# A change to a kernel

A Trainium2 kernel in raw Bass. Each change is traced through the code before it is run; then its result is given, and at the end why.

## The inputs

From the reference program:

~~~python
kernel_name = 'mk_recurrent_d1_jaxref_r8_1e2448'
~~~

The reference program's inputs, by name, type and shape:

~~~text
L0_attn_hidden_states: float32 [2, 512, 512]
L0_attn_in_proj_w: float32 [18560, 512]
L0_attn_conv_w: float32 [10240, 1, 4]
L0_attn_conv_b: float32 [10240]
L0_attn_dt_bias: float32 [128]
L0_attn_D: float32 [128]
L0_attn_norm_w: float32 [8192]
L0_attn_out_proj_w: float32 [512, 8192]
L0_ffn_w1: int32 [5504, 64]
L0_ffn_s1: float32 [11008]
L0_ffn_w2: int32 [5504, 64]
L0_ffn_s2: float32 [11008]
L0_ffn_w3: int32 [5504, 64]
L0_ffn_s3: float32 [11008]
~~~

## The kernel

This version passes the check below. Parts that the changes do not touch are left out, as marked.

~~~python
from contextlib import ExitStack
import concourse.bass as bass
from concourse import mybir
ALU = mybir.AluOpType
ACT = mybir.ActivationFunctionType
F32 = mybir.dt.float32
R32 = mybir.dt.float32r
I32 = mybir.dt.int32
P = 128
SEQS, SEQ, DIM = 2, 512, 512
KT = DIM // P
HEADS, HD = 128, 64
GROUPS, CHUNK = 8, 128
INTER = HEADS * HD
GCH = INTER // GROUPS
HALF = GCH // 2
GH = HEADS // GROUPS
NC = SEQ // CHUNK
TT = SEQS * SEQ // P
CONVS = GCH // P + 2
TILES = GCH // P
BODIES = SEQS * GROUPS
NQ = 4
Q_DT, Q_DEC, Q_CS, Q_CD = range(NQ)
EPS = 1e-5
DT_MIN, DT_MAX = 0.001, 100.0
HIDDEN = 1376
MT = HIDDEN // P
MREST = HIDDEN - MT * P
LM_BUFS = 4
SH = 4
Q_BUFS = (2, 1, 1)
LN_TILES = [(0, 2), (2, 4), (4, 8)]
X_POS = [0, 2, 4, 5, 6, 7, 8, 9]
BC_POS = [1, 3]
class Body:
    def __init__(self, n, seq, group):
        self.n, self.seq, self.group = n, seq, group
    def plus(self, d):
        m = self.seq + d
        if m == self.seq:
            return self
        return Body(self.n + d, m % SEQS, self.group + m // SEQS if m // SEQS else self.group)
    def exists(self):
        return not isinstance(self.n, int) or 0 <= self.n < BODIES
    def is_number(self, n):
        return isinstance(self.n, int) and self.n == n
def at(body, k, d):
    k += d
    return body.plus(k // TILES), k % TILES
def wait(eng, sem, count):
    if isinstance(count, int) and count <= 0:
        return
    eng.wait_ge(sem, count)
FILL, DRAIN = Body(-1, 1, -1), Body(BODIES, 0, GROUPS)
# ... lines 56 to 65 left out
def paired(n):
    return TILES // 2 <= n < TILES * (BODIES - 1) + TILES // 2
def group_exists(group):
    return not isinstance(group, int) or 0 <= group < GROUPS
def gate_piece(body, k):
    if body.seq == 1 and k >= 2:
        group, pos = body.group + 1, k - 2
    elif body.seq == 0 and k < 2:
        group, pos = body.group, k + 6
    else:
        return []
    return [(group, pos)] if group_exists(group) else []
def out_piece(body, k):
    return [(body.group, k)] if body.seq == 0 and body.exists() else []
def bc_piece(body, k):
    nx = body.plus(1)
    first = 3 if nx.seq else 2
    return [(nx, 1 if k == 4 else 0)] if k in (first, 4) and nx.exists() else []
def split_mm(pe, dst, terms):
    for i, (a_hi, a_lo, b_hi, b_lo) in enumerate(terms):
        pe.matmul(dst, a_hi, b_hi, start=(i == 0), stop=False)
        pe.matmul(dst, a_hi, b_lo, start=False, stop=False)
        mm = pe.matmul(dst, a_lo, b_hi, start=False, stop=(i == len(terms) - 1))
    return mm
def by_head(ap):
    return ap.rearrange("p (c j d) -> p c j d", j=2, d=HD)
def per_token(hp, q, k, chunks):
    return (hp[:, q, k, :].rearrange("p (j c) -> p c j", j=2)[:, 0:chunks, :].unsqueeze(3)
            .broadcast_to((P, chunks, 2, HD)))
def build(nc, x, w_conv, w_gate, w_out, w_dt, conv_p, norm_p, head_p, consts, w1q, w1s, w3q, w3s,
# ... lines 96 to 98 left out
    cs_d = nc.dram_tensor("cs_d", (SEQS, HEADS, SEQ), F32).ap()
    e_d = nc.dram_tensor("e_d", (SEQS, HEADS, SEQ), F32).ap()
    hp_d = nc.dram_tensor("hp_d", (SEQS, P, NQ, GROUPS, TILES, 2 * NC), F32).ap()
    mamba_d = nc.dram_tensor("mamba_d", (TT, P, DIM), F32).ap()
    with ExitStack() as ctx:
        def sem(name):
            return ctx.enter_context(nc.semaphore(name))
        def alloc(stack, name, shape, dt=F32):
            return stack.enter_context(nc.sbuf_tensor(name, [P] + shape, dt))
# ... lines 108 to 181 left out
        bank = [ctx.enter_context(nc.psum_tensor(f"bank{i}", [P, 512], F32)) for i in range(8)]
# ... lines 183 to 201 left out
        pa = sem("pa")
        pd = sem("pd")
        dt_done, wg_done = sem("dt_done"), sem("wg_done")
        qt_tr = sem("qt_tr")
# ... lines 206 to 235 left out
        min_done, exp_done, sc_done = sem("min_done"), sem("exp_done"), sem("sc_done")
# ... lines 237 to 261 left out
        def sums(body):
            return ps_x if body.is_number(BODIES - 1) else ps_g
        half = [slice(NC * b, NC * (b + 1)) for b in range(SEQS)]
        def token_steps(eng, b):
            eng.wait_ge(pa, (N_SOFT + N_EXPS) * b + N_SOFT)
            eng.wait_ge(pd, N_PD * b + 1)
            eng.tensor_tensor(qt[Q_DT][:, half[b], :], qt[Q_DT][:, half[b], :], ecs[:, half[b], :],
                              ALU.add).then_inc(dt_done, 1)
            eng.wait_ge(dt_done, 3 * b + 1)
            eng.tensor_scalar(qt[Q_DT][:, half[b], :], qt[Q_DT][:, half[b], :], DT_MIN, DT_MAX, ALU.max,
                              ALU.min).then_inc(dt_done, 1)
            eng.wait_ge(dt_done, 3 * b + 2)
            eng.tensor_scalar(qt[Q_CD][:, half[b], :], qt[Q_DT][:, half[b], :], heads[:, 2:3], None,
                              ALU.mult).then_inc(dt_done, 1)
        block = ctx.enter_context(nc.Block())
        N_SOFT = 3
        N_EXPS = NC + 1
        N_PD = 1 + NC
        def gate_raw_tile(group, pos):
            return [raw_g[:, :], raw_o[:, :], gate[:, 2, :], gate[:, 3, :]][pos] if group == 0 and pos < 4 else raw_g[:, :]
        def wait_gate_piece(eng, group, pos):
            if group == 0 and pos < 4:
                eng.wait_ge(gate0_in[pos], 16)
            else:
                eng.wait_ge(rawg_in, 16 * (8 * group + pos - 3))
        def bc_tile(body, i):
            return b_t[:, :] if i == 0 else c_t[:, body.seq, :]
        def bc_raw(body):
            if body.n == 0:
                return lm[3][:, 0:NC, :].rearrange("p c l -> p (c l)")
            return raw_g[:, :] if body.seq else raw_o[:, :]
        def sq_tile(kp):
            return sq_sum[:, :] if kp == 0 else gate[:, kp % 4, :]
        def gate_bank(body, k):
            return ps_g if body.exists() else (ps_y if k == 6 else ps_x)
        def wait_hp(eng, body):
            if body.n == 0:
                eng.wait_ge(hp0_ev, NQ)
            else:
                eng.wait_ge(hp_in[body.seq], 16 * (body.group + body.seq))
        def store_out(sp, t):
            sp.wait_ge(r2_done, t + 1)
            h = col_parts(t)[0]
            sp.dma_start(out_t[t][:, h], fh[:, t % 2, h]).then_inc(o_out[t % 2], 16)
# ... lines 306 to 309 left out
            def load_hp(body):
                wait(sp, st_done, TILES * (body.n - 1))
                sp.dma_start(hp[body.seq][:, :, :, :], hp_d[body.seq, :, :, body.group]).then_inc(hp_in[body.seq], 16)
# ... lines 313 to 369 left out
            def load_x(kx):
                wait(sp, wlo_x, kx - 1)
                sp.dma_start(raw_x[:, kx % 2, :], w_conv[0, X_POS[kx]]).then_inc(rawx_in[kx % 2], 16)
            def load_gate(pos):
                if pos < 4:
                    sp.dma_start(gate_raw_tile(0, pos), w_gate[0, pos]).then_inc(gate0_in[pos], 16)
                else:
                    sp.wait_ge(wlo_g, 1 if pos == 4 else pos)
                    sp.dma_start(raw_g[:, :], w_gate[0, pos]).then_inc(rawg_in, 16)
# ... lines 379 to 397 left out
            def load_up(m, k, m_rows, parts=(0, 1)):
                for i in parts:
                    wq, ws = ((w1q, w1s), (w3q, w3s))[i]
                    kb = k % Q_BUFS[i]
                    wait(sp, flo_done[i], m + 1 - Q_BUFS[i])
                    v = [up_cols(t, m_rows) for t in (q_raw[i][kb], q_s[i][kb])]
                    sp.dma_start(v[0], wq[:, :, bass.ds(m * P, m_rows)]).then_inc(q_in[i][kb], 16)
                    sp.dma_start(v[1], ws[:, :, bass.ds(m * P, m_rows)]).then_inc(q_in[i][kb], 16)
            def load_down(m, m_rows):
                wait(sp, flo_done[2], m)
                sp.dma_start(q_raw[2][0][0:m_rows, :], w2q[bass.ds(m * P, m_rows), :]).then_inc(q_in[2][0], 16)
                sp.dma_start(q_s[2][0][0:m_rows, :], w2s[bass.ds(m * P, m_rows), :]).then_inc(q_in[2][0], 16)
            def ahead(s):
                if s == 4:
                    sp.wait_ge(xp_done, TILES * BODIES)
                    load_up(0, 0, P)
                if s == 5:
                    load_up(1, 1, P, (0,))
                    load_down(0, P)
                if s == 7:
                    load_up(1, 1, P, (1,))
# ... lines 419 to 422 left out
            def load_q(m, k, rows):
                load_up(m, k, rows)
                load_down(m - 1, P)
# ... lines 426 to 441 left out
        def _(pe):
            def fp32_chunks(dst, lhs, rhs, chunks):
                for c in chunks:
                    mm = pe.matmul(dst[:, c * P:(c + 1) * P], lhs(c), rhs(c), start=True, stop=True)
                return mm
            def project_bc(bd, i):
                pe.wait_ge(wlo_b, 2 * bd.n + i + 1)
                t = slice(bd.seq * SEQ, (bd.seq + 1) * SEQ)
                split_mm(pe, ps_g[:, :], [
                    (conv_hi[2][:, q, :], conv_lo[2][:, q, :], xn_hi[:, q, t], xn_lo[:, q, t])
                    for q in range(KT)]).then_inc(bp_done, 1)
            def y_off(body, k):
                n = TILES * body.n + k
                pv, kp = at(body, k, -1)
                if pv.exists():
                    pe.wait_ge(st_done, n)
                    pe.wait_ge(y1_done, n - 1 if paired(n) and k % 2 else n)
                    fp32_chunks(ps_y, lambda c: state[:, c - 1, :], lambda c: c_t[:, pv.seq, c * P:(c + 1) * P],
                                range(1, NC)).then_inc(yo_done, 1)
# ... lines 461 to 470 left out
            def diag(n, dst):
                pe.wait_ge(xdt_done, n + 1)
                pe.wait_ge(sc_done, n + 1)
                for c in range(NC):
                    for j in range(2):
                        mm = pe.matmul(dst[HD * j:HD * j + HD, c * P:(c + 1) * P],
                                       xdt[n % 2][:, c * P + HD * j:c * P + HD * j + HD],
                                       lm[n % LM_BUFS][:, NC * j + c, :], start=True, stop=True)
                mm.then_inc(yd_done, 1)
            def two_diags(body, k):
                n = TILES * body.n + k
                pe.wait_ge(t0_done, n)
                diag(n - 1, ps_y)
                pe.wait_ge(xw_done, n + 1)
                diag(n, ps_x)
            def y_diag(body, k):
                n = TILES * body.n + k
                if body.exists():
                    if n == 0:
                        pe.wait_ge(pa, N_SOFT + N_EXPS + 1)
                        pe.wait_ge(pd, N_PD + 1)
                    wait(pe, t0_done, n)
                    diag(n, ps_y)
                    state_mm(body, k)
# ... lines 495 to 586 left out
            def turn_x(body, k):
                n = TILES * body.n + k
                bd, k1 = at(body, k, 1)
                if bd.exists():
                    pe.wait_ge(xs_done, TILES * bd.n + k1 + 1)
                    wait(pe, st_done, n + 1)
                    for c in range(NC):
                        mm = pe.transpose(ps_x[:, c * P:(c + 1) * P], xt[:, k1 % 4, c * P:(c + 1) * P], ident[:, :])
                    mm.then_inc(tx_done, 1)
            def step(body, k):
                y_off(body, k)
                conv(body, k)
                if paired(TILES * body.n + k) and k % 2 == 0:
                    state_mm(body, k)
                    gate_mm(body, k)
                    out_mm(body, k)
                elif paired(TILES * body.n + k):
                    two_diags(body, k)
                    gate_mm(body, k)
                    state_mm(body, k)
                    out_mm(body, k)
                elif body.is_number(BODIES - 1) and k == 5:
                    gate_mm(body, k)
                    y_diag(body, k)
                    out_mm(body, k)
                elif body.is_number(BODIES - 1) and k in (6, 7):
                    out_mm(body, k)
                    y_diag(body, k)
# ... lines 615 to 618 left out
                    up(0, 0, P, 0, k - 6)
                elif body.is_number(0) and k == 2:
                    y_diag(body, k)
                    gate_mm(body, k)
                elif body.is_number(0) and k == 3:
                    second_values()
                    y_diag(body, k)
# ... lines 626 to 635 left out
            def turn(t):
                pe.wait_ge(xn_done, t + 1)
                wait(pe, xnlo_done, t - 3)
                for k in range(KT):
                    mm = pe.transpose(bank[4 + t % 4][:, k * P:(k + 1) * P], x_in[:, t, k * P:(k + 1) * P], ident[:, :])
                mm.then_inc(xnt_done, 1)
# ... lines 642 to 651 left out
            def turn_q(b):
                for q in range(NQ):
                    for c in range(NC):
                        mm = pe.transpose(qt_bank[q][:, c * P:(c + 1) * P], qt[q][:, NC * b + c, :], ident[:, :])
                    mm.then_inc(qt_tr, 1)
            def second_values():
                pe.wait_ge(wg_done, 4)
                pe.wait_ge(qt_ev, NQ)
                turn_q(1)
# ... lines 661 to 668 left out
            pe.wait_ge(pa, 1)
            pe.wait_ge(pd, 1)
            conv(FILL, 5)
            for t in range(NC, TT):
# ... lines 673 to 709 left out
            def tile(m, k, rows):
                for b in range(SEQS):
                    for i in range(2):
                        up(m, k, rows, b, i)
# ... lines 714 to 732 left out
        def _(act):
            def round_x(body, k):
                bd, kx = at(body, k, 4)
                if bd.exists():
                    m = TILES * bd.n + kx
                    act.wait_ge(rawx_in[kx % 2], 16 * (TILES // 2 * bd.n + kx // 2 + 1))
                    wait(act, xp_done, m - 1)
                    act.activation(conv_hi[kx % 2][:, :, :], raw_x[:, kx % 2, :].rearrange("p (k j) -> p k j", k=KT),
                                   ACT.Copy).then_inc(whi_x, 1)
# ... lines 742 to 753 left out
            def round_bc(body, k):
                for bd, i in bc_piece(body, k):
                    act.wait_ge(rawb_in, 16 * (2 * bd.n + i + 1))
                    wait(act, bp_done, 2 * bd.n + i)
                    act.activation(conv_hi[2][:, :, :], bc_raw(bd).rearrange("p (k j) -> p k j", k=KT),
                                   ACT.Copy).then_inc(whi_b, 1)
            def round_gate(body, k):
                for group, pos in gate_piece(body, k):
                    wait_gate_piece(act, group, pos)
                    wait(act, gate_done, 2 * TILES * (group - 1) + TILES + (4 if pos < 4 else 8))
                    act.activation(gate_hi[pos // 4][:, pos % 4, :], raw_g[:, :], ACT.Copy).then_inc(whi_g, 1)
# ... lines 765 to 781 left out
            def weights(body, k):
                round_x(body, k)
                raw_bc(body, k)
                round_bc(body, k)
                round_gate(body, k)
                round_out(body, k)
# ... lines 788 to 798 left out
            def silu_gate(bd, kg):
                m = TILES * bd.n + kg
                act.wait_ge(gev_done, m + 1)
                act.activation(gate[:, kg % 4, :], gate[:, kg % 4, :], ACT.Silu).then_inc(gs_done, 1)
            def silu_x(bd, kx):
                m = TILES * bd.n + kx
                act.wait_ge(taps_x, 3 * m + 3)
                wait(act, y1_done, m - 3)
                act.activation(xt[:, kx % 4, :], z[:, kx % 2, :], ACT.Silu).then_inc(xs_done, 1)
# ... lines 808 to 816 left out
            def silu_bc(nx, i):
                act.wait_ge(taps_b, 3 * (2 * nx.n + i) + 3)
                act.activation(bc_tile(nx, i), bc_tile(nx, i), ACT.Silu).then_inc(bs_done, 1)
# ... lines 820 to 839 left out
            def late_silu(body, k):
                bd, kx = at(body, k, 3)
                if bd.exists():
                    silu_x(bd, kx)
            def work_b(body, k):
                raw_x_conv(body, k)
                rest(body, k)
# ... lines 847 to 868 left out
            def step(body, k):
                work_a(body, k)
                weights(body, k)
                work_b(body, k)
            def round_xn(b):
                for t in range(NC * b, NC * b + NC):
                    act.wait_ge(xnt_done, t + 1)
                    act.activation(xn_hi[:, :, t * P:(t + 1) * P],
                                   bank[4 + t % 4][:, :].rearrange("p (k j) -> p k j", k=KT), ACT.Copy
                                   ).then_inc(xnhi_done, 1)
            def softplus(b, src):
                soft_exp(b, src)
                soft_ln(b)
# ... lines 882 to 890 left out
            def soft_ln(b):
                act.wait_ge(pa, (N_SOFT + N_EXPS) * b + 2)
                act.activation(ecs[:, half[b], :], soft[:, half[b], :], ACT.Ln, bias=1.0).then_inc(pa, 1)
            def send_sums(b):
                act.wait_ge(pd, N_PD * (b + 1))
                act.dma_start(cs_d[b].rearrange("h (c l) -> h c l", c=NC), qt[Q_CS][:, half[b], :]).then_inc(cs_out[b], 16)
            def decays(b):
                act.activation(ecs[:, half[b], :], qt[Q_CS][:, half[b], :], ACT.Exp).then_inc(pa, 1)
                for c in range(NC * b, NC * b + NC):
                    act.activation(qt[Q_DEC][:, c, :], qt[Q_CS][:, c, :], ACT.Exp, bias=qt[Q_CS][:, c, CHUNK - 1:CHUNK],
                                   scale=-1.0).then_inc(pa, 1)
                act.wait_ge(pa, (N_SOFT + N_EXPS) * b + N_SOFT + 1)
                act.dma_start(e_d[b].rearrange("h (c l) -> h c l", c=NC), ecs[:, half[b], :]).then_inc(e_out[b], 16)
            def stage_hp(b):
                if b:
                    act.wait_ge(hp_out, 16 * b)
                for q in (Q_CS, Q_CD):
                    act.wait_ge(qt_tr, NQ * b + q + 1)
                    act.activation(stage[:, q, :, :, :].rearrange("p g k (j c) -> p c (g k) j", c=NC),
                                   qt_bank[q][:, :].rearrange("p (c u j) -> p c u j", c=NC, j=2),
                                   ACT.Copy, scale=-1.0 if q == Q_CS else 1.0).then_inc(qt_ev, 1)
            def first_hp():
                for q in range(NQ):
                    act.wait_ge(qt_tr, q + 1)
                    act.activation(hp[0][:, q, :, :].rearrange("p k (j c) -> p c k j", c=NC),
                                   qt_bank[q][:, :].rearrange("p (c g k j) -> p g c k j", c=NC, g=GROUPS, j=2)[:, 0],
                                   ACT.Copy, scale=-1.0 if q == Q_CS else 1.0).then_inc(hp0_ev, 1)
            act.dma_start(ident[:, :], consts[0]).then_inc(ident_in, 16)
            act.wait_ge(x_in_s[NC - 1], 16)
            act.dma_start(heads[:, :], head_p).then_inc(small_in, 16)
            act.dma_start(cw_all[:, :, :, :], conv_p).then_inc(small_in, 16)
            act.dma_start(mask[:, :], consts[1]).then_inc(small_in, 16)
            act.dma_start(nw_all[:, :, :], norm_p).then_inc(small_in, 16)
            act.wait_ge(wdt_in, 16)
            act.activation(wdt_hi[:, :, :], wdt_raw[:, :, :], ACT.Copy).then_inc(wdt_s, 1)
            round_xn(0)
            round_bc(FILL, 2)
            round_x(FILL, 4)
            round_x(FILL, 5)
            softplus(0, ps_a)
            raw_bc(FILL, 4)
            round_bc(FILL, 4)
            raw_x_conv(FILL, 5)
            round_x(FILL, 6)
            send_sums(0)
            round_xn(1)
            decays(0)
            act.wait_ge(dmm_done, 1)
            for j in range(2):
                o = slice(HD * j, HD * j + HD)
                act.activation(dc_all[o, :, :], ps_x[o, o].rearrange("p (g k) -> p g k", g=GROUPS), ACT.Copy
                               ).then_inc(dc_done, 1)
            raw_bc(FILL, 5)
            silu_bc(Body(0, 0, 0), 0)
            raw_x_conv(FILL, 6)
            first_hp()
            silu_bc(Body(0, 0, 0), 1)
            silu_x(Body(0, 0, 0), 0)
            silu_x(Body(0, 0, 0), 1)
            gate_raw(FILL, 6)
            round_x(FILL, 7)
            work_a(FILL, 7)
            raw_x_conv(FILL, 7)
            gate_raw(FILL, 7)
            stage_hp(0)
            soft_exp(1, ps_y)
            def send_hp(k):
                for b in range(SEQS):
                    if k == 2 * b + 1:
                        act.wait_ge(qt_ev, NQ * (b + 1))
                        act.dma_start(hp_d[b], stage[:, :, :, :, :]).then_inc(hp_out, 16)
            def first_steps(body, k):
                if k in (1, 2):
                    raw_x_conv(body, k)
                    round_x(body, k)
                if k == 2:
                    send_sums(1)
                    decays(1)
                if k == 3:
                    stage_hp(1)
                else:
                    work_a(body, k)
                if k in (0, 3):
                    raw_x_conv(body, k)
                    round_x(body, k)
                if k == 0:
                    soft_ln(1)
                if k == 3:
                    work_a(body, k)
                round_bc(body, k)
                round_gate(body, k)
                round_out(body, k)
                rest(body, k)
                send_hp(k)
            def step(body, k):
                if body.n == 0 and k < 4:
                    first_steps(body, k)
                else:
                    work_a(body, k)
                    weights(body, k)
                    work_b(body, k)
            def unpack(m, k, h, rows, parts):
                for i in parts:
                    act.wait_ge(val_done[i], m + 1)
                    if i < 2:
                        wait(act, up_done, 2 * m - 2)
                        act.activation(up_hi[i][k][:, :, 0:rows],
                                       up_cols(q_s[i][k % Q_BUFS[i]], rows),
                                       ACT.Copy).then_inc(fhi_done[i], 1)
                    else:
                        act.activation(w2_hi[0:rows, m, :], q_s[i][0][0:rows, :], ACT.Copy).then_inc(fhi_done[i], 1)
            def ahead(s):
                if s == 5:
                    act.wait_ge(bs_done, 2 * BODIES)
                    act.wait_ge(wlo_g, 8 * GROUPS)
                    act.wait_ge(wlo_o, TILES * GROUPS)
                if s in (5, 6):
                    unpack(0, 0, 0, P, UP[s - 5:s - 4])
            def drain(k):
                if k == 1:
                    unpack(1, 1, 0, P, UP)
            over_bodies(act, step, ahead, drain=drain)
            act.wait_ge(acc_done, NC * BODIES)
            unpack(0, 0, 0, P, DOWN)
            def silus_up(m, k, rows):
                for b in range(SEQS):
                    act.wait_ge(up_done, 2 * m + b + 1)
                    wait(act, fm_done, 2 * m + b - 1)
                    act.activation(fa[0:rows, b, :], bank[4 * k + 2 * b][0:rows, :], ACT.Silu).then_inc(fs_done, 1)
            def hidden(m, k, rows):
                for b in range(SEQS):
                    act.wait_ge(fm_done, 2 * m + b + 1)
                    act.activation(h_hi[0:rows, m, b * SEQ:(b + 1) * SEQ], fh[0:rows, b, :],
                                   ACT.Copy).then_inc(hhi_done, 1)
            staggered(act, unpack, hidden, silus_up)
            for t in range(TT):
                for i, h in enumerate(col_parts(t)):
                    act.wait_ge(dn_done, t + i + 1)
                    if t == 0:
                        act.wait_ge(hlo_done, 2 * (MT + 1))
                    wait(act, o_out[t % 2], 16 * (t // 2))
                    src = bank[4 + t % 4] if i == 0 else bank[0]
                    act.activation(fh[:, t % 2, h], src[:, h], ACT.Silu).then_inc(g_done, 1)
            act.wait_ge(r2_done, TT + 1)
            act.dma_start(out_t[TT - 1][:, DIM // 2:DIM], fh[:, (TT - 1) % 2, DIM // 2:DIM]).then_inc(o_out[(TT - 1) % 2], 16)
        @block.vector
        def _(dve):
            def taps(bd, pos, dst, src, ready, done, i):
                dve.wait_ge(ready, i + 1)
                for d in range(1, 4):
                    if d > 1:
                        dve.wait_ge(done, 3 * i + d - 1)
                    dve.scalar_tensor_tensor(dst[:, d:SEQ], src[:, 0:SEQ - d], cw_all[:, bd.group, pos, 3 - d:4 - d],
                                             dst[:, d:SEQ], ALU.mult, ALU.add).then_inc(done, 1)
            def mask_gm(body, k):
                n = TILES * body.n + k
                nx = body.plus(1)
                if k == 7 and nx.exists():
                    dve.wait_ge(gm_mm, nx.n + 1)
                    wait(dve, sc_done, n + 1)
                    dve.tensor_tensor(gm[:, :, :], ps_g[:, :].rearrange("p (c l) -> p c l", c=NC),
                                      mask[:, :].unsqueeze(1).broadcast_to((P, NC, CHUNK)), ALU.mult
                                      ).then_inc(gm_done, 1)
            def smallest(body, k):
                bd, kr = at(body, k, 2)
                if bd.exists():
                    m = TILES * bd.n + kr
                    if kr == 0:
                        wait_hp(dve, bd)
                    dve.wait_ge(row_in[m % LM_BUFS], 16 * (m // LM_BUFS + 1))
                    dve.scalar_tensor_tensor(lm[m % LM_BUFS][:, :, :],
                                             hp[bd.seq][:, Q_CS, kr, :].unsqueeze(2).broadcast_to((P, 2 * NC, CHUNK)),
                                             -1.0, lm[m % LM_BUFS][:, :, :], ALU.mult, ALU.min).then_inc(min_done, 1)
            def scores(body, k):
                bd, k1 = at(body, k, 1)
                if bd.exists():
                    m = TILES * bd.n + k1
                    dve.wait_ge(exp_done, m + 1)
                    if k1 == 0:
                        dve.wait_ge(gm_done, bd.n + 1)
                    lm_c = lm[m % LM_BUFS][:, :, :].rearrange("p (j c) l -> p j (c l)", j=2)
                    dve.scalar_tensor_tensor(lm_c, lm_c, 1.0, gm[:, :, :].rearrange("p c l -> p (c l)").unsqueeze(1)
                                             .broadcast_to((P, 2, SEQ)), ALU.mult, ALU.mult).then_inc(sc_done, 1)
            def step(body, k):
                n = TILES * body.n + k
                nx = body.plus(1)
                pv, kp = at(body, k, -1)
                before = body.plus(-1)
                if k == 1 and before.exists():
                    dve.wait_ge(ss_mm, before.n + 1)
                    wait(dve, rv_done, before.n)
                    if body.exists():
                        dve.tensor_reduce(tok_sum[:, :], sums(before)[:, :].rearrange("p (c j) -> p c j", c=NC),
                                          mybir.AxisListType.X, ALU.add).then_inc(red_done, 1)
                        dve.wait_ge(red_done, before.n + 1)
                    dve.tensor_scalar(rstd_sum[:, :], tok_sum[:, :] if body.exists() else sums(before)[:, 0:NC], EPS,
                                      None, ALU.add).then_inc(rs_done, 1)
                if body.exists():
                    dve.wait_ge(tx_done, n + 1)
                    if k == 0:
                        wait_hp(dve, body)
                    wait(dve, yd_done, n - 1)
                    dve.tensor_tensor(by_head(xdt[n % 2][:, :]), by_head(ps_x[:, :]),
                                      per_token(hp[body.seq], Q_DT, k, NC), ALU.mult).then_inc(xdt_done, 1)
                    wait(dve, st_mm, n)
                    dve.tensor_tensor(by_head(xw[:, :]), by_head(ps_x[:, 0:(NC - 1) * P]),
                                      per_token(hp[body.seq], Q_DEC, k, NC - 1), ALU.mult).then_inc(xw_done, 1)
                if pv.exists():
                    dve.wait_ge(yo_done, n)
                    dve.wait_ge(ec_in[kp % 2], 32 * (TILES // 2 * pv.n + kp // 2 + 1))
                    dve.tensor_tensor(ec[kp % 2][:, :], ps_y[:, P:NC * P], ec[kp % 2][:, :], ALU.mult
                                      ).then_inc(t0_done, 1)
                if k == 0 and body.exists():
                    dve.wait_ge(bt_mm, body.n + 1)
                    wait(dve, st_mm, n)
                    dve.tensor_copy(b_tok[:, :, :], ps_g[:, :].rearrange("p (c n) -> p c n", c=NC)
                                    ).then_inc(bt_done, 1)
                mask_gm(body, k)
                if k in (4, 5) and nx.exists():
                    taps(nx, BC_POS[k - 4], bc_tile(nx, k - 4), ps_g, tap0_b, taps_b, 2 * nx.n + k - 4)
                if k == 2 and before.exists():
                    dve.wait_ge(rv_done, before.n + 1)
                    dve.wait_ge(o_done, TILES * (before.n + 1))
                    dve.wait_ge(zero_done, 1)
                    wait(dve, acc_done, NC * before.n)
                    for c in range(NC):
                        t = NC * before.seq + c
                        dve.scalar_tensor_tensor(acc[:, t, :], ps_o[c][:, :], rstd[:, c:c + 1], acc[:, t, :],
                                                 ALU.mult, ALU.add).then_inc(acc_done, 1)
                if n == 1:
                    token_steps(dve, 1)
                elif n == 2:
                    smallest(body, 1)
                elif n == 3:
                    stage_hp(1)
                    smallest(body, 2)
                    smallest(body, 3)
                else:
                    smallest(body, k)
                crowded = (k == 2 and before.exists()) or (k in (4, 5) and nx.exists()) or n in (1, 2, 3)
                if not crowded:
                    scores(body, k)
                def inner(ky, src):
                    m = TILES * body.n + ky
                    dve.wait_ge(yd_done, m + 1)
                    wait(dve, lo_done, m - 1)
                    wait(dve, sq_done, m - 1)
                    dve.scalar_tensor_tensor(yt[:, ky % 2, :], xt[:, ky % 4, :], dc_all[:, body.group, ky:ky + 1],
                                             src[:, :], ALU.mult, ALU.add).then_inc(y1_done, 1)
                def taps_x_conv():
                    bd, kx = at(body, k, 3)
                    if bd.exists():
                        taps(bd, X_POS[kx], z[:, kx % 2, :], ps_a, tap0_x, taps_x, TILES * bd.n + kx)
                if body.exists() and not paired(n):
                    inner(k, ps_y)
                elif paired(n) and k % 2:
                    inner(k - 1, ps_y)
                    inner(k, ps_x)
                    taps_x_conv()
                if body.exists():
                    dve.wait_ge(st_mm, n + 1)
                    wait(dve, yo_done, n)
                    dve.tensor_copy(state[:, 0, :], ps_x[:, 0:P]).then_inc(st0_done, 1)
                    for c in range(1, NC - 1):
                        dve.wait_ge((st0_done, st1_done)[c - 1], n + 1 if c == 1 else 2 * n + 2)
                        for j in range(2):
                            o = slice(HD * j, HD * j + HD)
                            ins = dve.scalar_tensor_tensor(
                                state[:, c, o], state[:, c - 1, o], hp[body.seq][:, Q_CD, k, NC * j + c:NC * j + c + 1],
                                ps_x[:, c * P + HD * j:c * P + HD * j + HD], ALU.mult, ALU.add)
                            if c == 1:
                                ins.then_inc(st1_done, 1)
                    ins.then_inc(st_done, 1)
                if not (paired(n) and k % 2):
                    taps_x_conv()
                if n == 1:
                    cumulate(1)
                if crowded:
                    scores(body, k)
            def moments(g):
                for t in range(*LN_TILES[g]):
                    dve.wait_ge(x_in_s[t], 16)
                    dve.bn_stats(bn[:, t, :], x_in[:, t, :]).then_inc(bn_done, 1)
            def combine(g):
                first, end = LN_TILES[g]
                for t in range(first, end):
                    dve.wait_ge(bn_done, first + t + 1)
                    dve.bn_aggr(mv[:, t, :], bn[:, t, :]).then_inc(bn_done, 1)
            def norm(g):
                dve.wait_ge(lnr_done, 2 * g + 2)
                for t in range(*LN_TILES[g]):
                    dve.tensor_scalar(x_in[:, t, :], x_in[:, t, :], mv[:, t, 0:1], ln_r[:, t:t + 1], ALU.subtract,
                                      ALU.mult).then_inc(xn_done, 1)
            def low_xn(b):
                for t in range(NC * b, NC * b + NC):
                    dve.wait_ge(xnhi_done, t + 1)
                    o = slice(t * P, (t + 1) * P)
                    dve.tensor_tensor(xn_lo[:, :, o], bank[4 + t % 4][:, :].rearrange("p (k j) -> p k j", k=KT),
                                      xn_hi[:, :, o].bitcast(F32), ALU.subtract).then_inc(xnlo_done, 1)
            def relu_dt(b, src):
                dve.wait_ge(pa, (N_SOFT + N_EXPS) * b + 1)
                dve.tensor_scalar(qt[Q_DT][:, half[b], :].rearrange("p c l -> p (c l)"), src[:, :],
                                  heads[:, 0:1], 0.0, ALU.add, ALU.max).then_inc(pd, 1)
            def cumulate(b):
                dve.wait_ge(dt_done, 3 * (b + 1))
                for c in range(NC * b, NC * b + NC):
                    dve.tensor_tensor_scan(qt[Q_CS][:, c, :], ones[:, :], qt[Q_CD][:, c, :], 0.0, ALU.mult,
                                           ALU.add).then_inc(pd, 1)
            def stage_hp(b):
                if b:
                    dve.wait_ge(hp_out, 16 * b)
                for q in (Q_DT, Q_DEC):
                    dve.wait_ge(qt_tr, NQ * b + q + 1)
                    if b == 0:
                        dve.wait_ge(hp0_ev, q + 1)
                    dve.tensor_copy(stage[:, q, :, :, :].rearrange("p g k (j c) -> p c (g k) j", c=NC),
                                    qt_bank[q][:, :].rearrange("p (c u j) -> p c u j", c=NC, j=2)).then_inc(qt_ev, 1)
            first = Body(0, 0, 0)
            moments(0)
            combine(0)
            moments(1)
            norm(0)
            combine(1)
            norm(1)
            dve.wait_ge(wdt_s, 1)
            dve.tensor_tensor(wdt_lo[:, :, :], wdt_raw[:, :, :], wdt_hi[:, :, :].bitcast(F32),
                              ALU.subtract).then_inc(wdtlo_s, 1)
            low_xn(0)
            moments(2)
            combine(2)
            dve.wait_ge(small_in, 16 * 4)
            dve.wait_ge(ident_in, 16)
            dve.memset(ones[:, :], 1.0)
            dve.tensor_copy(d_row[:, :], heads[:, 1:2].broadcast_to((P, P))).then_inc(pick_done, 1)
            for j in range(2):
                dve.tensor_copy(pick[:, j, :], ident[:, :].rearrange("p (t j) -> p j t", j=2)[:, j, :]
                                ).then_inc(pick_done, 1)
            relu_dt(0, ps_a)
            norm(2)
            token_steps(dve, 0)
            cumulate(0)
            taps(first, BC_POS[0], bc_tile(first, 0), ps_g, tap0_b, taps_b, 0)
            taps(first, X_POS[0], z[:, 0, :], ps_a, tap0_x, taps_x, 0)
            low_xn(1)
            taps(first, BC_POS[1], bc_tile(first, 1), ps_g, tap0_b, taps_b, 1)
            taps(first, X_POS[1], z[:, 1, :], ps_a, tap0_x, taps_x, 1)
            smallest(FILL, 6)
            mask_gm(FILL, 7)
            stage_hp(0)
            scores(FILL, 7)
            taps(first, X_POS[2], z[:, 0, :], ps_a, tap0_x, taps_x, 2)
            smallest(FILL, 7)
            relu_dt(1, ps_y)
            dve.wait_ge(dc_done, 2)
            def unpack(m, k, h, rows, parts):
                for i in parts:
                    if isinstance(m, int) and m == 0:
                        dve.wait_ge(sh_in, 16)
                    if i < 2:
                        kb = k % Q_BUFS[i]
                        dve.wait_ge(q_in[i][kb], 32 * (h + 1) if Q_BUFS[i] > 1 else 32 * (m + 1))
                        q, sc = up_cols(q_raw[i][kb], rows), up_cols(q_s[i][k % Q_BUFS[i]], rows)
                        dve.tensor_scalar(q, q, sh[:, 0, 0:1], sh[:, 1, 0:1], ALU.logical_shift_left,
                                          ALU.arith_shift_right).then_inc(nib_done[i], 1)
                        dve.wait_ge(nib_done[i], m + 1)
                        dve.scalar_tensor_tensor(sc, q, 1.0, sc, ALU.mult, ALU.mult).then_inc(val_done[i], 1)
                    else:
                        dve.wait_ge(q_in[i][0], 32 * (m + 1))
                        for c in range(SH):
                            q = q_raw[i][0][0:rows, :].rearrange("p (j c) -> p c j", c=SH)[:, c, :]
                            dve.tensor_scalar(q, q, sh[0:rows, 0, c:c + 1], sh[0:rows, 1, c:c + 1],
                                              ALU.logical_shift_left, ALU.arith_shift_right).then_inc(nib_done[i], 1)
                        dve.wait_ge(nib_done[i], SH * m + SH)
                        dve.scalar_tensor_tensor(q_s[i][0][0:rows, :], q_raw[i][0][0:rows, :], 1.0,
                                                 q_s[i][0][0:rows, :], ALU.mult, ALU.mult).then_inc(val_done[i], 1)
            def ahead(s):
                if s in (5, 6):
                    unpack(0, 0, 0, P, UP[s - 5:s - 4])
            def drain(k):
                if k == 1:
                    unpack(1, 1, 0, P, UP)
            over_bodies(dve, step, ahead, drain=drain)
            unpack(0, 0, 0, P, DOWN)
            def hidden(m, k, rows):
                for b in range(SEQS):
                    dve.wait_ge(fs_done, 2 * m + b + 1)
                    wait(dve, hlo_done, 2 * m + b - 1)
                    dve.tensor_tensor(fh[0:rows, b, :], bank[4 * k + 2 * b + 1][0:rows, :], fa[0:rows, b, :],
                                      ALU.mult).then_inc(fm_done, 1)
            staggered(dve, unpack, hidden)
            for t in range(TT):
                for i, h in enumerate(col_parts(t)):
                    dve.wait_ge(g_done, t + i + 1)
                    dve.wait_ge(s_in[t % 2], 32 * (t // 2 + 1))
                    dve.tensor_tensor(fh[:, t % 2, h], fh[:, t % 2, h], fa[:, t % 2, h], ALU.mult).then_inc(r1_done, 1)
                    dve.wait_ge(r1_done, t + i + 1)
                    dve.scalar_tensor_tensor(fh[:, t % 2, h], fh[:, t % 2, h], 1.0, q_s[t % 2][0][:, h], ALU.mult,
                                             ALU.add).then_inc(r2_done, 1)
        @block.gpsimd
        def _(pool):
            pool.memset(neg_half[:, :], -0.5).then_inc(init_p, 1)
            pool.memset(one[:, :], 1.0).then_inc(init_p, 1)
            def deviation(g):
                t = slice(*LN_TILES[g])
                pool.wait_ge(bn_done, 2 * LN_TILES[g][1])
                pool.tensor_scalar(ln_r[:, t], mv[:, t, 1], EPS, None, ALU.add).then_inc(lnr_done, 1)
                if g == 0:
                    pool.wait_ge(init_p, 1)
                pool.wait_ge(lnr_done, 2 * g + 1)
                pool.tensor_tensor(ln_r[:, t], ln_r[:, t], neg_half[:, t], ALU.pow).then_inc(lnr_done, 1)
            def weigh(b):
                pool.wait_ge(pa, (N_SOFT + N_EXPS) * (b + 1))
                pool.wait_ge(pd, N_PD * (b + 1))
                pool.tensor_tensor(qt[Q_DEC][:, half[b], :], qt[Q_DEC][:, half[b], :], qt[Q_DT][:, half[b], :],
                                   ALU.mult).then_inc(wg_done, 1)
                pool.tensor_copy(qt[Q_CD][:, half[b], :],
                                 ecs[:, half[b], CHUNK - 1:CHUNK].broadcast_to((P, NC, CHUNK))).then_inc(wg_done, 1)
            def low_x(kx):
                pool.wait_ge(whi_x, kx + 1)
                pool.tensor_tensor(conv_lo[kx % 2][:, :, :], raw_x[:, kx % 2, :].rearrange("p (k j) -> p k j", k=KT),
                                   conv_hi[kx % 2][:, :, :].bitcast(F32), ALU.subtract).then_inc(wlo_x, 1)
            def low_bc(i):
                pool.wait_ge(whi_b, i + 1)
                pool.tensor_tensor(conv_lo[2][:, :, :], bc_raw(Body(0, 0, 0)).rearrange("p (k j) -> p k j", k=KT),
                                   conv_hi[2][:, :, :].bitcast(F32), ALU.subtract).then_inc(wlo_b, 1)
            def split_gate(pos):
                wait_gate_piece(pool, 0, pos)
                pool.tensor_copy(gate_hi[pos // 4][:, pos % 4, :], gate_raw_tile(0, pos)).then_inc(whi_g, 1)
                pool.wait_ge(whi_g, pos + 1)
                pool.tensor_tensor(gate_lo[pos // 4][:, pos % 4, :], gate_raw_tile(0, pos),
                                   gate_hi[pos // 4][:, pos % 4, :].bitcast(F32), ALU.subtract).then_inc(wlo_g, 1)
            def low_y(body, k):
                n = TILES * body.n + k
                kp = at(body, k, -1)[1]
                pool.wait_ge(hi_done, n)
                wait(pool, o_done, n - 2)
                pool.tensor_tensor(y_lo[:, kp % 2, :], yt[:, kp % 2, :], y_hi[:, kp % 2, :].bitcast(F32),
                                   ALU.subtract).then_inc(lo_done, 1)
            def step(body, k):
                n = TILES * body.n + k
                pv, kp = at(body, k, -1)
                before = body.plus(-1)
                if k == 1 and before.exists():
                    pool.wait_ge(rs_done, before.n + 1)
                    wait(pool, acc_done, NC * before.n)
                    pool.tensor_tensor(rstd[:, :], rstd_sum[:, :], neg_half[:, 0:NC], ALU.pow).then_inc(rv_done, 1)
                chain_late = paired(n) and k % 2
                def gated():
                    pool.wait_ge(t0_done, n)
                    pool.wait_ge(y1_done, n)
                    pool.tensor_tensor(yt[:, kp % 2, P:SEQ], yt[:, kp % 2, P:SEQ], ec[kp % 2][:, :], ALU.add
                                       ).then_inc(add_done, 1)
                    pool.wait_ge(gs_done, n)
                    pool.wait_ge(add_done, n)
                    pool.tensor_tensor(yt[:, kp % 2, :], yt[:, kp % 2, :], gate[:, kp % 4, :], ALU.mult
                                       ).then_inc(yg_done, 1)
                def sum_sq():
                    pool.wait_ge(sq_done, n)
                    wait(pool, sqa_done, (TILES - 1) * pv.n + kp - 1)
                    pool.tensor_tensor(sq_sum[:, :], sq_sum[:, :], sq_tile(kp), ALU.add).then_inc(sqa_done, 1)
                if pv.exists() and not chain_late:
                    gated()
                bd, kx = at(body, k, 4)
                if bd.exists():
                    pool.wait_ge(whi_x, TILES * bd.n + kx + 1)
                    pool.tensor_tensor(conv_lo[kx % 2][:, :, :],
                                       raw_x[:, kx % 2, :].rearrange("p (k j) -> p k j", k=KT),
                                       conv_hi[kx % 2][:, :, :].bitcast(F32), ALU.subtract).then_inc(wlo_x, 1)
                if paired(n) and k == 0:
                    sum_sq()
                if n == 2:
                    weigh(1)
                for bd, i in bc_piece(body, k):
                    pool.wait_ge(whi_b, 2 * bd.n + i + 1)
                    pool.tensor_tensor(conv_lo[2][:, :, :], bc_raw(bd).rearrange("p (k j) -> p k j", k=KT),
                                       conv_hi[2][:, :, :].bitcast(F32), ALU.subtract).then_inc(wlo_b, 1)
                if n == 1:
                    pool.wait_ge(pd, SEQS * N_PD)
                for group, pos in gate_piece(body, k):
                    pool.wait_ge(whi_g, 8 * group + pos + 1)
                    pool.tensor_tensor(gate_lo[pos // 4][:, pos % 4, :], raw_g[:, :],
                                       gate_hi[pos // 4][:, pos % 4, :].bitcast(F32), ALU.subtract).then_inc(wlo_g, 1)
                for group, pos in out_piece(body, k):
                    pool.wait_ge(whi_o, TILES * group + pos + 1)
                    pool.tensor_tensor(wout_lo[pos // 4][:, pos % 4, :], raw_o[:, :],
                                       wout_hi[pos // 4][:, pos % 4, :].bitcast(F32), ALU.subtract).then_inc(wlo_o, 1)
                if chain_late:
                    gated()
                low_first = (body.is_number(BODIES - 1) and k >= 5) or body.is_number(BODIES) or chain_late
                if low_first and pv.exists():
                    low_y(body, k)
                if pv.exists() and kp > 0 and body.exists() and not (paired(n) and k == 0):
                    sum_sq()
                if pv.exists() and not low_first:
                    low_y(body, k)
                if k == 6 and body.is_number(0):
                    pool.wait_ge(hp_out, 16 * SEQS)
                    pool.wait_ge(qt_tr, NQ * SEQS)
                    pool.memset(acc[:, :, :], 0.0).then_inc(zero_done, 1)
            deviation(0)
            deviation(1)
            split_gate(0)
            low_bc(0)
            low_x(0)
            deviation(2)
            pool.wait_ge(pd, N_PD)
            low_bc(1)
            low_x(1)
            split_gate(1)
            split_gate(2)
            weigh(0)
            split_gate(3)
            low_x(2)
            split_gate(4)
            low_x(3)
            split_gate(5)
            def unpack(m, k, h, rows, parts):
                for i in parts:
                    pool.wait_ge(fhi_done[i], m + 1)
                    if i < 2:
                        pool.tensor_tensor(up_lo[i][k][:, :, 0:rows], up_cols(q_s[i][k % Q_BUFS[i]], rows), up_hi[i][k][:, :, 0:rows].bitcast(F32),
                                           ALU.subtract).then_inc(flo_done[i], 1)
                    else:
                        pool.tensor_tensor(w2_lo[0:rows, m, :], q_s[i][0][0:rows, :], w2_hi[0:rows, m, :].bitcast(F32),
                                           ALU.subtract).then_inc(flo_done[i], 1)
            def ahead(s):
                if s in (5, 6):
                    unpack(0, 0, 0, P, UP[s - 5:s - 4])
            def drain(k):
                if k == 2:
                    unpack(1, 1, 0, P, UP)
            over_bodies(pool, step, ahead, drain=drain)
            unpack(0, 0, 0, P, DOWN)
            pool.wait_ge(mamba_out, 16 * SEQS)
            def hidden(m, k, rows):
                for b in range(SEQS):
                    t = slice(b * SEQ, (b + 1) * SEQ)
                    pool.wait_ge(hhi_done, 2 * m + b + 1)
                    pool.tensor_tensor(h_lo[0:rows, m, t], fh[0:rows, b, :], h_hi[0:rows, m, t].bitcast(F32),
                                       ALU.subtract).then_inc(hlo_done, 1)
            staggered(pool, unpack, hidden)
def up_cols(t, rows):
    return t[:, :].rearrange("p (k j) -> p k j", k=KT)[:, :, 0:rows]
def over_tiles(eng, tile, first=1):
    if first == 1:
        tile(1, 1, P)
    with eng.Fori(1, MT // 2) as i:
        for k in range(2):
            tile(i * 2 + k, k, P)
    tile(MT, MT % 2, MREST)
def col_parts(t):
    return [slice(0, DIM // 2), slice(DIM // 2, DIM)] if t == TT - 1 else [slice(0, DIM)]
UP, DOWN = (0, 1), (2,)
def staggered(eng, unpack, hidden, early=None):
    if early:
        early(0, 0, P)
    hidden(0, 0, P)
    with eng.Fori(1, MT // 2) as i:
        for k in range(2):
            unpack(i * 2 + k, k, i, P, UP)
            if early:
                early(i * 2 + (k - 1), 1 - k, P)
            unpack(i * 2 + (k - 1), 1 - k, i, P, DOWN)
            hidden(i * 2 + (k - 1), 1 - k, P)
    unpack(MT, MT % 2, MT // 2, MREST, UP)
    if early:
        early(MT - 1, (MT - 1) % 2, P)
    unpack(MT - 1, (MT - 1) % 2, 0, P, DOWN)
    hidden(MT - 1, (MT - 1) % 2, P)
    if early:
        early(MT, MT % 2, MREST)
    unpack(MT, MT % 2, 0, MREST, DOWN)
    hidden(MT, MT % 2, MREST)
def kernel(**inputs):
    import numpy as np
    import concourse.bacc as bacc
    from concourse.bass_utils import run_bass_kernel_spmd as run
    a = {k[3:]: np.asarray(v) for k, v in inputs.items()}
    keep = np.ascontiguousarray
    wt = a["attn_in_proj_w"].T
    g_w = wt[:, 0:INTER]
    x_w = wt[:, INTER:2 * INTER].reshape(DIM, GROUPS, 8, P)
    b_w = wt[:, 2 * INTER:2 * INTER + GROUPS * P].reshape(DIM, GROUPS, 1, P)
    c_w = wt[:, 2 * INTER + GROUPS * P:2 * INTER + 2 * GROUPS * P].reshape(DIM, GROUPS, 1, P)
    def conv_order(x, b, c, axis):
        parts = np.split(x, 8, axis)
        return np.concatenate([parts[0], b, parts[1], c] + parts[2:], axis)
    w_conv = conv_order(x_w, b_w, c_w, 2).reshape(KT, P, GROUPS, CONVS, P).transpose(2, 3, 1, 0, 4)
    w_gate = g_w.reshape(KT, P, GROUPS, 2, HALF).transpose(2, 3, 0, 1, 4)
    w_out = a["attn_out_proj_w"].T.reshape(GROUPS, 8, P, DIM)
    w_dt = wt[:, 2 * INTER + 2 * GROUPS * P:].reshape(KT, P, HEADS).transpose(1, 0, 2)
    cwb = np.concatenate([a["attn_conv_w"][:, 0, :], a["attn_conv_b"][:, None]], 1)
    cx = cwb[0:INTER].reshape(GROUPS, 8, P, 5)
    cb = cwb[INTER:INTER + GROUPS * P].reshape(GROUPS, 1, P, 5)
    cc = cwb[INTER + GROUPS * P:].reshape(GROUPS, 1, P, 5)
    conv_p = conv_order(cx, cb, cc, 1).transpose(2, 0, 1, 3)
    norm_p = a["attn_norm_w"].reshape(GROUPS, 8, P).transpose(2, 0, 1)
    neg_a = -np.arange(1, HEADS + 1, dtype=np.float32)
    head_p = np.stack([a["attn_dt_bias"], a["attn_D"], neg_a], 1)
    consts = np.stack([np.eye(P, dtype=np.float32), np.triu(np.ones((P, P), np.float32))])
    def up(w, s):
        q = w.reshape(HIDDEN, KT, 64).transpose(2, 1, 0)
        sc = s.reshape(HIDDEN, KT, 2).transpose(2, 1, 0)
        return (np.broadcast_to(q[None], (2, 64, KT, HIDDEN)).reshape(P, KT, HIDDEN),
                np.broadcast_to(sc[:, None], (2, 64, KT, HIDDEN)).reshape(P, KT, HIDDEN))
    w1q, w1s = up(a["ffn_w1"], a["ffn_s1"])
    w3q, w3s = up(a["ffn_w3"], a["ffn_s3"])
    rows = a["ffn_w2"].shape[0]
    w2q = np.broadcast_to(a["ffn_w2"][:, None], (rows, 2, 64)).reshape(DIM, HIDDEN).T
    w2s = np.broadcast_to(a["ffn_s2"][:, None], (2 * rows, 64)).reshape(DIM, HIDDEN).T
    low = (np.arange(P)[:, None] + HIDDEN * np.arange(DIM)[None, :]) // 64 % 2
    shifts = np.stack([np.where(low, 28, 0), np.where(low, 28, 4)]).astype(np.int32)
    ins = dict(x=a["attn_hidden_states"], w_conv=w_conv.reshape(GROUPS, CONVS, P, DIM),
               w_gate=w_gate.reshape(GROUPS, 8, P, DIM), w_out=w_out, w_dt=w_dt, conv_p=conv_p, norm_p=norm_p,
               head_p=head_p, consts=consts, w1q=w1q, w1s=w1s, w3q=w3q, w3s=w3s, w2q=w2q, w2s=w2s, shifts=shifts)
    nc = bacc.Bacc("TRN2", target_bir_lowering=False, num_devices=1)
    arrays, args = {}, {}
    for name, v in ins.items():
        arrays[name + "_dram"] = v = keep(v)
        args[name] = nc.dram_tensor(name + "_dram", v.shape, mybir.dt.from_np(v.dtype), kind="ExternalInput").ap()
    args["out"] = nc.dram_tensor("out_dram", (SEQS, SEQ, DIM), F32, kind="ExternalOutput").ap()
    build(nc, **args)
    return run(nc, [arrays], core_ids=[0]).results[0]["out_dram"]
~~~

## The check

Each version is built for the chip and then run in the instruction-level simulator with its race detector on. The run must end, and the outputs must be finite and agree with the reference within bounds. A version can fail by a data race, a semaphore race, a deadlock, NaN or inf, wrong values, a read of memory that it has not written, or a refusal by the build. The simulator fills memory that was never written with NaN and refuses most reads of bytes that still belong to an earlier tile.

## Change 1, to the kernel above

~~~diff
--- before.py
+++ after.py
@@ -1117,9 +1117,7 @@
                         t = NC * before.seq + c
                         dve.scalar_tensor_tensor(acc[:, t, :], ps_o[c][:, :], rstd[:, c:c + 1], acc[:, t, :],
                                                  ALU.mult, ALU.add).then_inc(acc_done, 1)
-                if n == 1:
-                    token_steps(dve, 1)
-                elif n == 2:
+                if n == 2:
                     smallest(body, 1)
                 elif n == 3:
                     stage_hp(1)
@@ -1163,7 +1161,7 @@
                     ins.then_inc(st_done, 1)
                 if not (paired(n) and k % 2):
                     taps_x_conv()
-                if n == 1:
+                if n == 2:
                     cumulate(1)
                 if crowded:
                     scores(body, k)
@@ -1365,7 +1363,7 @@
                     pool.tensor_tensor(conv_lo[2][:, :, :], bc_raw(bd).rearrange("p (k j) -> p k j", k=KT),
                                        conv_hi[2][:, :, :].bitcast(F32), ALU.subtract).then_inc(wlo_b, 1)
                 if n == 1:
-                    pool.wait_ge(pd, SEQS * N_PD)
+                    token_steps(pool, 1)
                 for group, pos in gate_piece(body, k):
                     pool.wait_ge(whi_g, 8 * group + pos + 1)
                     pool.tensor_tensor(gate_lo[pos // 4][:, pos % 4, :], raw_g[:, :],
~~~

### Trace

1. Hunks, in order.
 - DVE `step`, first hunk: the branch `if n == 1: token_steps(dve, 1)` goes, and `elif n == 2` becomes the head of the chain. It touches qt[Q_DT], qt[Q_CD], dt_done, and the branch choice for n = 1.
 - DVE `step`, second hunk: `cumulate(1)` moves from n = 1 to n = 2. It touches qt[Q_CS], ones, pd.
 - Pool `step`: `pool.wait_ge(pd, SEQS * N_PD)` at n = 1 becomes `token_steps(pool, 1)`.

2. Operands of the moved block on Pool. It runs one tensor_tensor and two tensor_scalars on qt, ecs and heads. All three come from other SBUF instructions (DMA, ACT, DVE), and Pool's `weigh` already touches qt and ecs, so no PSUM is involved. Its waits are pa >= 8 + 3 = 11 and pd >= 5 + 1 = 6. `soft_ln(1)` on ACT at k = 0 and `relu_dt(1, ps_y)` before the DVE loop bring those. Between its own instructions it waits dt_done >= 4 and then 5. The Trainium skill's page on GPSIMD says consecutive Pool instructions are no barrier between cores; these waits supply the order anyway.

3. Consumer of dt_done. `cumulate(1)` waits `dve.wait_ge(dt_done, 6)`, and the third Pool instruction gives 6. Then pd climbs from 6 to 10 at the end of DVE step 2. `weigh(1)` on Pool at n = 2 waits pd >= 10 and pa >= 16, so its reads of qt[Q_DT] and ecs stay covered.

4. Is there a cycle at step 2? ACT at k = 2 issues `raw_x_conv`, `round_x`, then `send_sums(1)`, which waits pd >= 10. DVE reaches `cumulate(1)` after tx_done >= 3, yd_done >= 3, lo_done >= 1, st_mm >= 3 and the taps for kx = 5. The sc_done >= 3 behind yd_done comes from the scores at the end of DVE step 1. The low_y giving lo_done 1 is Pool at n = 1, after token_steps whose waits are met. The taps follow `raw_x_conv(body, 2)`, issued before `send_sums`. No printed line closes a cycle; `work_a`, `rest` and `state_mm` are left out.

5. The removed Pool wait. At n = 1 it stood before gate_lo and wout_lo writes. Those allocations are not printed, so whether they share bytes with anything the scan reads stays open.

6. What does DVE now run at n = 1? The chain reads `if n == 2: smallest(body, 1)`, `elif n == 3: ...`, `else: smallest(body, k)`. With n = 1 the else branch applies, so `smallest(body, 1)` runs at n = 1 and again at n = 2. `at(body, 1, 2)` gives m = 3 both times, on lm[3], with row_in[3] >= 16 both times.

7. Values for m = 3. The operation is min(-hp, lm[3]), which is idempotent as long as exp has not yet overwritten lm[3]. `scores(FILL, 7)` for m = 0 is fed by `work_a(FILL, 7)`, so exp runs for m = k + 1 and m = 3 belongs to `work_a(body, 2)`. That follows `send_sums(1)`, hence pd = 10, hence the second smallest. The repeat at m = 3 therefore does no harm to the value.

8. The count is another matter. Before: FILL 6, FILL 7, n = 0 give min_done 1, 2, 3; n = 2 gives 4 (m = 3); n = 3 gives 5 and 6 (m = 4, 5). After: n = 1 gives 4, n = 2 gives 5 (m = 3 again), n = 3 gives 6 and 7. The wait before exp of row m lies in left-out `work_a`; the counter's one increment per row means m + 1. For m = 4 that is 5, now met at n = 2 before `smallest(body, 2)` has touched lm[0].

9. Does something else order exp of m = 4 after its min? ACT at k = 3 runs `stage_hp(1)` (qt_tr >= 7, 8), then `raw_x_conv`, `round_x` and `work_a`. DVE at n = 3 runs its own `stage_hp(1)` (qt_tr >= 5, 6) and then the min. Both follow the PE transposes, and neither printed chain has ACT wait for DVE's min on lm[0]. ACT's exp and DVE's `scalar_tensor_tensor` then both access lm[0] unordered. The offset of one persists for every later row, so ACT's wait on min_done is always met one row early.

10. Weighing. The move of token_steps and cumulate holds up on the printed lines; the fall-through to `else` breaks the min_done count. The first fault expected is an unordered access to lm[0] between exp and min at row 4, with wrong values as its consequence. A deadlock through unseen row loads is less likely.

Verdict before the run: it fails with a data race (chance of passing: 4 in 100).

### Result

The version failed with a data race.

~~~text
RaceCondition: Single-core race (core 0)
READ(lm0) without proper synchronization with prior op WRITE(lm0) which is DVE instruction #119, but this READ is only synchronized with DVE instructions through #112.
Prior Instruction I-16694 : DVE TensorScalarPtr wait:S[row_in0]>=32 out=[dt.float32@lm0_set:[[1024, 128], [1, 1024]]] in=[dt.float32@hp0_set+160:[[256, 128], [1, 8], [0, 128]], -1, dt.float32@lm0_set:[[1024, 128], [1, 1024]]] op0=AluOpType.mult reverse0=False op1=AluOpType.min reverse1=False apply_transpose=False is_tensor_scalar_addr=False is_scalar_tensor_tensor=True is_tensor_tensor_scan=False negate_second_output=False  update:S[min_done]++1
Current Instruction I-12077 : ACT Activation wait:S[min_done]>=5 out=[dt.float32@lm0_set:[[1024, 128], [1, 128]]] in=[dt.float32@lm0_set:[[1024, 128], [1, 128]], dt.float32@hp0_set+160:[[256, 128], [1, 1]], 1, 0] func=ActivationFunctionType.Exp 
~~~

## Trying a fix

Steps 6, 8 and 9 found it: the ACT Exp on lm0 waits min_done >= 5, already met at n = 2 by the repeated m = 3 min, before DVE #119 (row 4, row_in0 >= 32) writes. Restoring an empty n = 1 branch realigns the count.

~~~diff
--- before.py
+++ after.py
@@ -1118,5 +1118,7 @@
                         dve.scalar_tensor_tensor(acc[:, t, :], ps_o[c][:, :], rstd[:, c:c + 1], acc[:, t, :],
                                                  ALU.mult, ALU.add).then_inc(acc_done, 1)
-                if n == 2:
+                if n == 1:
+                    pass
+                elif n == 2:
                     smallest(body, 1)
                 elif n == 3:
~~~

With no min at n = 1, min_done reads 4 for m = 3 and 5 only once row 4 is done, as in the passing kernel. token_steps stays on Pool and cumulate(1) at n = 2. The remaining risk is the removed Pool wait on pd before the gate_lo and wout_lo writes, whose allocations are left out. The race named a DVE write issued after cumulate(1), which suggests that the scan ran without a report. Chance of passing: 86 in 100.

The patched version passed the check.

The run confirms that the empty `n == 1` branch cures the race with `token_steps(pool, 1)` and the later `cumulate(1)` both kept; the patched version was not run on a chip. It adds no wait and gives up no part of the change. The final `else:` could exclude n = 1 instead. The forecast's worry about the `gate_lo` and `wout_lo` allocations rests on left-out lines; the check reported nothing there, and no run tested the dropped `pd` wait alone.

## Why change 1 failed

The deciding rule comes from the printed increments and the message: a wait for a count stands for a particular row only while the increments made before that row is done are those that the count assumes, here one to `min_done` for each row. Before the change, the branch for n = 1 ran `token_steps` and kept that step out of the `else`, so the count followed the rows. A chip would be harmed too (not run): engines order themselves only by semaphores, as the Trainium skill's overview says, so exp may read the row before its min.

The trace in hindsight. Steps 6 and 8 decided it: the fall-through at n = 1, then the count running one row early. Both hold.

Steps 7 to 9 rested on the left-out `work_a` for the exp and its wait; the message confirms the guessed `min_done` count, while the step in which that exp is issued stays unprinted. The doubts left by steps 4 and 5, a cycle through the moved `cumulate(1)` and the removed `pd` wait on Pool, are settled for the simulator: the patched version keeps both moves and passes.

To carry over. When a branch is deleted from an if/elif chain that ends in `else`, check which branch its case now takes, and recount every semaphore that branch increments against the waits that count on it.
